# A change to a kernel

A Trainium2 kernel in Tile for eight cores. Each change is traced through the code before it is run; then its result is given, and at the end why.

## The inputs

From the reference program:

~~~python
kernel_name = 'mk_prb_d1_jaxref_r8_c2dca7'
_drawn_inputs = setup_float32
def setup_float32(seed: int=0):
    np.random.seed(seed)
    _w = jnp.asarray
    def _L0_attn_setup():
        import math
        import jax, jax.numpy as jnp
        import numpy as np
        B, S, D, H = (1, 256, 256, 16)
        HD = D // H
        SCALE = HD ** (-0.5)
        EPS = 1e-05
        def _layernorm(y, w, b):
            mu = jnp.mean(y, -1, keepdims=True)
            var = jnp.mean((y - mu) ** 2, -1, keepdims=True)
            return (y - mu) * jax.lax.rsqrt(var + EPS) * w + b
        key = jax.random.key(0)
        ks = jax.random.split(key, 8)
        std = D ** (-0.5)
        return {'x': jax.random.normal(ks[0], (B, S, D), jnp.float32), 'wq': jax.random.normal(ks[1], (D, D), jnp.float32) * std, 'wk': jax.random.normal(ks[2], (D, D), jnp.float32) * std, 'wv': jax.random.normal(ks[3], (D, D), jnp.float32) * std, 'wg': jax.random.normal(ks[4], (D, D), jnp.float32) * std, 'wo': jax.random.normal(ks[5], (D, D), jnp.float32) * std, 'ln_w': jnp.ones((D,), jnp.float32), 'ln_b': jnp.zeros((D,), jnp.float32)}
    _L0_attn_in = _L0_attn_setup()
    def _L0_ffn_setup():
        import jax, jax.numpy as jnp
        import numpy as np
        B, S, H = (1, 64, 256)
        I = 192
        E = 32
        K = 4
        SCALE = 1.8
        key = jax.random.key(0)
        ks = jax.random.split(key, 9)
        init = lambda k, shape: jax.random.normal(k, shape, jnp.float32) * (1.0 / np.sqrt(shape[-1]))
        return {'x': jax.random.normal(ks[0], (B, S, H), jnp.float32), 'router_w': init(ks[1], (E, H)), 'router_b': jnp.zeros((E,), jnp.float32), 'gate_w': init(ks[2], (E, I, H)), 'up_w': init(ks[3], (E, I, H)), 'down_w': init(ks[4], (E, H, I)), 'shared_gate_w': init(ks[5], (I, H)), 'shared_up_w': init(ks[6], (I, H)), 'shared_down_w': init(ks[7], (H, I))}
    _L0_ffn_in = _L0_ffn_setup()
    _d = {'L0_attn_x': _L0_attn_in['x'], 'L0_attn_wq': _L0_attn_in['wq'], 'L0_attn_wk': _L0_attn_in['wk'], 'L0_attn_wv': _L0_attn_in['wv'], 'L0_attn_wg': _L0_attn_in['wg'], 'L0_attn_wo': _L0_attn_in['wo'], 'L0_attn_ln_w': _L0_attn_in['ln_w'], 'L0_attn_ln_b': _L0_attn_in['ln_b'], 'L0_ffn_router_w': _L0_ffn_in['router_w'], 'L0_ffn_router_b': _L0_ffn_in['router_b'], 'L0_ffn_gate_w': _L0_ffn_in['gate_w'], 'L0_ffn_up_w': _L0_ffn_in['up_w'], 'L0_ffn_down_w': _L0_ffn_in['down_w'], 'L0_ffn_shared_gate_w': _L0_ffn_in['shared_gate_w'], 'L0_ffn_shared_up_w': _L0_ffn_in['shared_up_w'], 'L0_ffn_shared_down_w': _L0_ffn_in['shared_down_w']}
    _x0 = _d['L0_attn_x']
    _d['L0_attn_x'] = jax.random.normal(jax.random.fold_in(jax.random.key(0), 1), (2, 512, 256), dtype=_x0.dtype)
    del _x0
    return _d
def setup_float32(seed=0):
    import zlib
    import numpy as np
    out = dict(_drawn_inputs(seed))
    spreads = {'L0_attn_ln_w': (1.0, 0.2), 'L0_attn_ln_b': (0.0, 0.1), 'L0_ffn_router_b': (0.0, 0.1)}
    factors = {}
    for name, (base, spread) in spreads.items():
        noise = np.random.default_rng([zlib.crc32(name.encode()), seed]).standard_normal(out[name].shape)
        drawn = base * np.exp(spread * noise) if base else spread * noise
        out[name] = jnp.asarray(drawn.astype(out[name].dtype))
    for name, factor in factors.items():
        out[name] = (out[name] * factor).astype(out[name].dtype)
    return out
def setup_inputs():
    return {k: jnp.asarray(v).astype(jnp.bfloat16) for k, v in setup_float32(0).items()}
~~~

## The kernel

This version passes the check below.

~~~python
import math
from contextlib import ExitStack
import numpy as np
import ml_dtypes
import concourse.bass as bass
from concourse import mybir
BF = mybir.dt.bfloat16
F32 = mybir.dt.float32
I32 = mybir.dt.int32
ACT = mybir.ActivationFunctionType
ALU = mybir.AluOpType
SH = ("core_a", "core_b", "hbm")
GROUP = [list(range(8))]
NE, CAP, EPS = 32, 32, 1e-5
ENG = {getattr(mybir.EngineType, n) for n in ("PE", "Activation", "DVE", "Pool", "SP")}
def input_shard_spec():
    return {
        "L0_ffn_gate_w": (SH, None, None),
        "L0_ffn_up_w": (SH, None, None),
        "L0_ffn_down_w": (SH, None, None),
    }
def _consts():
    p = np.arange(128)
    tri = (p[:, None] < p[None, :]).astype(np.float32)
    causal = (p[:, None] <= p[None, :]).astype(np.float32)
    ident = np.eye(128, dtype=np.float32)
    iota1 = np.broadcast_to(np.arange(CAP, dtype=np.float32) - 256.0, (128, CAP))
    blk = (p[:, None] // 16 == p[None, :] // 16).astype(np.float32)
    lin = np.linspace(np.float32(math.log(1 / 32)), np.float32(math.log(1 / 64)), 16)
    gam = 1.0 - np.exp(lin.astype(np.float64))
    t = np.arange(128)
    dq = np.zeros((128, 2, 128))
    dke = np.zeros((128, 2, 128))
    dko = np.zeros((128, 2, 128))
    for m in range(2):
        h = (m * 128 + p) // 16
        g = gam[h][:, None]
        dq[:, m] = g ** t[None, :] * 0.25
        dk = g ** (-t[None, :].astype(np.float64))
        ev = (h % 2 == 0)[:, None]
        dke[:, m] = dk * ev
        dko[:, m] = dk * (~ev)
    first = np.concatenate([tri - 256.0 * ident, iota1], 1)
    dv = gam[None, :] ** (128.0 - p[:, None])
    second = np.concatenate(
        [causal, blk, dq.reshape(128, 256), dke.reshape(128, 256), dko.reshape(128, 256), dv], 1
    )
    cf = np.zeros((8, 8, 16, 16, 16))
    for r in range(8):
        for i in range(r % 4):
            for d in range(16):
                cf[r, r // 4 * 4 + i, d, :, d] = gam ** (128.0 * (r % 4 - i - 1))
    bf = ml_dtypes.bfloat16
    return first.astype(bf), second.astype(bf), cf.reshape(8, 128, 256).astype(bf)
def kernel(tc, ins, outs):
    nc = tc.nc
    c1, c2, dwn = _consts()
    consts = [nc.inline_tensor(c, name=n) for c, n in ((c1, "kc_first"), (c2, "kc_second"), (dwn, "kc_prev"))]
    with (
        tc.sbuf_pool(name="sb", bufs=1) as sb,
        tc.psum_pool(name="pp", bufs=7) as pp,
        tc.psum_pool(name="pf", bufs=1) as pf,
        tc.manual_schedule(engines=ENG),
        ExitStack() as stack,
    ):
        _body(tc, nc, ins, outs, consts, sb, pp, pf, stack)
def _body(tc, nc, ins, outs, consts, sb, pp, pf, stack):
    x = ins["L0_attn_x"].rearrange("b s d -> (b s) d")
    out = outs[0].rearrange("b s d -> (b s) d")
    c1d, c2d, dwd = consts
    def T(shape, dt=BF, name=None):
        return sb.tile(shape, dt, name=name)
    def PS(dt=F32):
        return pp.tile([128, 512 if dt == F32 else 1024], dt, name="ps", tag="ps")
    def V(out, in0, in1, op):
        return nc.vector.tensor_tensor(out=out, in0=in0, in1=in1, op=op)
    mm, tp_ = nc.tensor.matmul, nc.tensor.transpose
    xs = T([128, 8, 256], name="xs")
    xr = x.rearrange("(n p) d -> p n d", p=128)
    rw = T([NE, 256], name="rw")
    bb = T([128, NE], name="bb")
    k1 = T([128, 128 + CAP], name="k1")
    gu = T([128, 2, 2, 768], name="gu")
    dA = T([128, 1024], name="dA")
    dB = T([128, 1024], name="dB")
    wg = T([128, 2, 256], name="wg")
    wo = T([128, 2, 256], name="wo")
    wn = T([128, 3, 2, 256], name="wn")
    def ldx(eng, a):
        eng.dma_start(out=xs[:, a:a + 2, :], in_=xr[:, a:a + 2, :])
    def ldw(eng, i, n):
        eng.dma_start(out=wn[:, i], in_=ins["L0_attn_" + n].rearrange("(b p) d -> p b d", p=128))
    epst = T([128, 1], F32, name="epst")
    nc.vector.memset(epst[:], EPS)
    nones = T([128, 128], name="nones")
    nc.vector.memset(nones[:], -1.0 / 256)
    fin = pf.tile([128, 256], F32, name="fin")
    def keep_warm(n):
        for _ in range(n):
            mm(fin[:, 0:128], lhsT=nones[:], rhs=nones[:], start=True, stop=True)
    keep_warm(2)
    pid_p = nc.tensor.partition_id()
    pid_v = nc.vector.partition_id()
    wA = T([128, 2, NE], name="wA")
    wB = T([128, 2, NE], F32, name="wB")
    wC = T([128, 2, NE], name="wC")
    wD = T([128, 2, NE], name="wD")
    warm = T([128, 1], F32, name="warm")
    k2 = T([128, 1040], name="k2")
    causal, blkm = k2[:, 0:128], k2[:, 128:256]
    dq, dke, dko, dv = k2[:, 256:512], k2[:, 512:768], k2[:, 768:1024], k2[:, 1024:1040]
    cf = T([128, 256], name="cf")
    sgn = T([96, 2, 2, 256], name="sgn")
    sdn = T([128, 2, 192], name="sdn")
    lnn = T([128, 2, 2], name="lnn")
    lnf = T([128, 2, 2], F32, name="lnf")
    tri, iota1 = k1[:, 0:128], k1[:, 128:128 + CAP]
    ldx(nc.sync, 0)
    ldx(nc.scalar, 2)
    nc.scalar.activation(out=warm[:], in_=epst[:], func=ACT.Silu)
    ldx(nc.sync, 4)
    ldx(nc.gpsimd, 6)
    nc.scalar.dma_start(out=rw[:], in_=ins["L0_ffn_router_w"][:, :])
    nc.sync.dma_start(out=k1[:], in_=c1d[:, :])
    nc.sync.dma_start(out=bb[:], in_=ins["L0_ffn_router_b"][:].partition_broadcast(128))
    ldw(nc.scalar, 0, "wq")
    tr = nc.sync.dma_start_transpose
    tr(out=gu[:, 1], in_=ins["L0_ffn_gate_w"].rearrange("e i h -> (e i) h"))
    tr(out=gu[:, 0], in_=ins["L0_ffn_up_w"].rearrange("e i h -> (e i) h"))
    dwr = ins["L0_ffn_down_w"].rearrange("e h i -> (e h) i")
    tr(out=dA[:].unsqueeze(1), in_=dwr[:, 0:128])
    tr(out=dB[:].unsqueeze(1), in_=dwr[:, 64:192])
    tr(out=wg[:], in_=ins["L0_attn_wg"][:, :])
    tr(out=wo[:], in_=ins["L0_attn_wo"][:, :])
    nc.sync.dma_start(out=sdn[:], in_=ins["L0_ffn_shared_down_w"].rearrange("(b p) i -> p b i", p=128))
    nc.sync.dma_start(out=lnn[:, 0], in_=ins["L0_attn_ln_w"].rearrange("(m p) -> p m", p=128), allow_slow_non_contiguous=True)
    nc.sync.dma_start(out=lnn[:, 1], in_=ins["L0_attn_ln_b"].rearrange("(m p) -> p m", p=128), allow_slow_non_contiguous=True)
    ones = T([128, 128], name="ones")
    nc.gpsimd.memset(ones[:], 1.0)
    ident = T([128, 128], name="ident")
    nc.gpsimd.affine_select(out=ident[:], in_=ones[:], pattern=[[-1, 128]], compare_op=ALU.is_equal, fill=0.0, base=0, channel_multiplier=1)
    ident = ident[:]
    nhalf = T([128, 4], F32, name="nhalf")
    nc.gpsimd.memset(nhalf[:], -0.5)
    ldw(nc.gpsimd, 1, "wk")
    ldw(nc.gpsimd, 2, "wv")
    nc.gpsimd.dma_start(out=sgn[:, 0], in_=ins["L0_ffn_shared_gate_w"].rearrange("(b p) d -> p b d", p=96))
    nc.gpsimd.dma_start(out=sgn[:, 1], in_=ins["L0_ffn_shared_up_w"].rearrange("(b p) d -> p b d", p=96))
    pid_g = nc.gpsimd.partition_id()
    hA = T([128, 4, 2, 128], name="hA")
    hB = T([128, 4, 2, 128], name="hB")
    nc.vector.memset(hB[0:64].rearrange("p e c s -> p (e c s)"), 0.0)
    xT = T([128, 2, 2, 512], name="xT")
    st = T([128, 8, 6], F32, name="st")
    mv = T([128, 8, 2], F32, name="mv")
    std = T([128, 8], F32, name="std")
    rstd = T([128, 8], F32, name="rstd")
    nmr = T([128, 8], F32, name="nmr")
    zs = T([128, 8, NE], F32, name="zs")
    m8 = T([128, 8, 8], F32, name="m8")
    mk = T([128, 8, NE], name="mk")
    disp = T([128, 8, 4, CAP], name="disp")
    xn = T([128, 8, 256], name="xn")
    poss = {}
    wqkv = T([128, 2, 768], name="wqkv")
    wq, wkv = wqkv[:, :, 0:256], wqkv[:, :, 256:768]
    lgs = {}
    rtb = {}
    def router_w_t0():
        rtb[1] = rt = PS(BF)
        for k in range(2):
            tp_(rt[:, k * NE:(k + 1) * NE], rw[:, k * 128:(k + 1) * 128], ident[0:NE, 0:NE])
    def router_w_t1():
        nc.vector.tensor_copy(wA[:].rearrange("p k e -> p (k e)"), rtb[1][:, 0:2 * NE])
    def router_w_b():
        wb = PS()
        for i in range(2):
            for k in range(2):
                mm(wb[:, i * NE:(i + 1) * NE], lhsT=nones[:], rhs=wA[:, k, :], start=k == 0, stop=k == 1)
        rtb[0] = wb
    def router_w_c():
        V(wB[:].rearrange("p k e -> p (k e)"), rtb[0][:, 0:2 * NE], wA[:].rearrange("p k e -> p (k e)"), ALU.add)
    def router_w_d():
        nc.scalar.copy(wC[:], wB[:])
    def router_w_e():
        V(wD[:], wB[:], wC[:], ALU.subtract)
    txs = {}
    def x_transpose(hf):
        tx = PS(BF)
        for k in range(2):
            for j in range(4):
                tp_(tx[:, (k * 4 + j) * 128:(k * 4 + j + 1) * 128], xs[:, hf * 4 + j, k * 128:(k + 1) * 128], ident)
        txs[hf] = tx
    def x_evac(hf):
        nc.scalar.copy(xT[:, hf].rearrange("p k t -> p (k t)"), txs[hf][:])
    def bn(j):
        nc.vector.bn_stats(out=st[:, j, :], in_=xs[:, j, :])
    def ag(j):
        nc.vector.bn_aggr(out=mv[:, j, :], in_=st[:, j, :])
    def rstdev(hf):
        j0 = hf * 4
        nc.vector.tensor_scalar(out=std[:, j0:j0 + 4], in0=mv[:, j0:j0 + 4, 1], scalar1=EPS, scalar2=None, op0=ALU.add)
        nc.gpsimd.tensor_tensor(out=rstd[:, j0:j0 + 4], in0=std[:, j0:j0 + 4], in1=nhalf[:], op=ALU.pow)
    def logits(hf):
        lg = PS()
        for j in range(4):
            for i, w in enumerate((wC, wD)):
                for k in range(2):
                    mm(lg[:, j * NE:(j + 1) * NE], lhsT=xT[:, hf, k, j * 128:(j + 1) * 128], rhs=w[:, k, :],
                       start=(i == 0 and k == 0), stop=(i == 1 and k == 1))
        lgs[hf] = lg
    def norm_coef(hf):
        j0 = hf * 4
        nc.vector.scalar_tensor_tensor(out=nmr[:, j0:j0 + 4], in0=mv[:, j0:j0 + 4, 0], scalar=-1.0, in1=rstd[:, j0:j0 + 4], op0=ALU.mult, op1=ALU.mult)
    def norm_act(j):
        nc.scalar.activation(out=xn[:, j, :], in_=xs[:, j, :], func=ACT.Identity, scale=rstd[:, j:j + 1], bias=nmr[:, j:j + 1])
    def norm_pool(j):
        nc.gpsimd.tensor_scalar(out=xn[:, j, :], in0=xs[:, j, :], scalar1=rstd[:, j:j + 1], scalar2=nmr[:, j:j + 1], op0=ALU.mult, op1=ALU.add)
    def zh(hf):
        return zs[:, hf * 4:hf * 4 + 4, :]
    def z_scale(hf):
        V(zh(hf), lgs[hf][:, 0:4 * NE].rearrange("p (j e) -> p j e", e=NE), rstd[:, hf * 4:hf * 4 + 4].unsqueeze(2).to_broadcast([128, 4, NE]), ALU.mult)
    def z_bias(hf):
        V(zh(hf), zh(hf), bb[:].unsqueeze(1).to_broadcast([128, 4, NE]), ALU.add)
    def z_max(hf):
        for j in range(hf * 4, hf * 4 + 4):
            nc.vector.max(out=m8[:, j, :], in_=zs[:, j, :])
    def z_mask(hf):
        V(mk[:, hf * 4:hf * 4 + 4], zh(hf), m8[:, hf * 4:hf * 4 + 4, 3:4].to_broadcast([128, 4, NE]), ALU.is_ge)
        positions(hf)
    def positions(hf):
        poss[hf] = PS()
        mm(poss[hf][:, 0:128], lhsT=tri, rhs=mk[:, hf * 4:hf * 4 + 4].rearrange("p j e -> p (j e)"), start=True, stop=True)
    def dispatch(hf, slots, cs=(0, 1)):
        j0 = hf * 4
        p3 = poss[hf][:, 0:128].rearrange("p (j e) -> p j e", e=NE)
        for c in cs:
            V(disp[:, j0 + 2 * c:j0 + 2 * c + 2],
              p3[:, 2 * c:2 * c + 2, bass.ds(pid_v * 4, 4)].unsqueeze(3).to_broadcast([128, 2, 4, CAP]),
              slots.unsqueeze(1).unsqueeze(1).to_broadcast([128, 2, 4, CAP]), ALU.is_equal)
    xTa = T([128, 2, 128], name="xTa")
    lo = T([128, NE], F32, name="lo")
    mo8 = T([128, 8], F32, name="mo8")
    pmo = T([128, NE], name="pmo")
    th = T([128, NE], F32, name="th")
    den = T([128, NE], F32, name="den")
    ex = T([128, NE], F32, name="ex")
    exm = T([128, NE], F32, name="exm")
    ssum = T([128, 1], F32, name="ssum")
    rsum = T([128, 1], F32, name="rsum")
    cmb = T([128, NE], name="cmb")
    po = T([128, 8, 8, 16], name="po")
    pw = T([128, 8, 8, 16], name="pw")
    pwT = T([128, 8, 128], name="pwT")
    def combine_a(pmp):
        nc.vector.tensor_copy(lo[:].unsqueeze(1), zs[:, bass.ds(pid_v, 1), :])
        nc.vector.tensor_copy(pmo[:], pmp[:, 0:NE])
        nc.vector.max(out=mo8[:], in_=lo[:])
        nc.vector.tensor_scalar(out=lo[:], in0=lo[:], scalar1=mo8[:, 0:1], scalar2=None, op0=ALU.subtract)
    def bc4(a, e):
        return a[:].rearrange("p (r e) -> p e r", e=4)[:, e].unsqueeze(1).unsqueeze(3).to_broadcast([128, 2, 8, 16])
    def combine_po(es, slots):
        io = slots.rearrange("p (ch a) -> p ch a", a=16).unsqueeze(2).to_broadcast([128, 2, 8, 16])
        for e in es:
            nc.vector.tensor_tensor(out=po[:, e * 2:e * 2 + 2], in0=bc4(pmo, e), in1=io, op=ALU.is_equal)
    def combine_pw(es):
        for e in es:
            nc.gpsimd.tensor_tensor(out=pw[:, e * 2:e * 2 + 2], in0=po[:, e * 2:e * 2 + 2], in1=bc4(cmb, e), op=ALU.mult)
    def combine_th():
        nc.scalar.activation(out=th[:], in_=lo[:], func=ACT.Tanh, scale=0.5)
    def combine_1():
        nc.vector.tensor_scalar(out=den[:], in0=th[:], scalar1=-1.0, scalar2=1.0, op0=ALU.mult, op1=ALU.add)
    def combine_2():
        nc.vector.reciprocal(den[:], den[:])
    def combine_3():
        nc.vector.scalar_tensor_tensor(out=ex[:], in0=th[:], scalar=1.0, in1=den[:], op0=ALU.add, op1=ALU.mult)
    def combine_4():
        nc.vector.scalar_tensor_tensor(out=exm[:], in0=pmo[:], scalar=0.0, in1=ex[:], op0=ALU.is_lt, op1=ALU.mult, accum_out=ssum[:])
    def combine_5():
        nc.vector.reciprocal(rsum[:], ssum[:])
    def combine_6():
        nc.vector.tensor_scalar(out=cmb[:], in0=exm[:], scalar1=rsum[:], scalar2=1.8, op0=ALU.mult, op1=ALU.mult)
    def combine_t(half):
        pt = PS(BF)
        for i in range(4):
            tp_(pt[:, i * 128:(i + 1) * 128], pw[:, half * 4 + i].rearrange("p r a -> p (r a)"), ident)
        nc.scalar.copy(pwT[:, half * 4:half * 4 + 4].rearrange("p b t -> p (b t)"), pt[:, 0:512])
    sgu = T([128, 2, 2, 2, 96], name="sgu")
    sd = T([96, 2, 256], name="sd")
    sA = T([96, 256], name="sA")
    hs = T([96, 256], name="hs")
    wts = {}
    def shared_w():
        wts[2] = wt = PS(BF)
        for k in range(2):
            for q in range(2):
                for i in range(2):
                    n = (k * 2 + q) * 2 + i
                    tp_(wt[:, n * 96:(n + 1) * 96], sgn[:, q, i, k * 128:(k + 1) * 128], ident[0:96, 0:96])
    def shared_w_copy():
        nc.scalar.copy(sgu[:].rearrange("p k q b i -> p (k q b i)"), wts[2][:, 0:768])
    def shared_d():
        wt = PS(BF)
        for i in range(2):
            for h in range(2):
                tp_(wt[0:96, (i * 2 + h) * 128:(i * 2 + h + 1) * 128], sdn[:, h, i * 96:(i + 1) * 96], ident)
        nc.scalar.copy(sd[:].rearrange("p b h -> p (b h)"), wt[0:96, 0:512])
    def shared_x():
        psg = PS()
        for q in range(2):
            for i in range(2):
                n = q * 2 + i
                for k in range(2):
                    mm(psg[0:96, n * 128:(n + 1) * 128], lhsT=sgu[:, k, q, i, :], rhs=xTa[:, k, :], start=k == 0, stop=k == 1)
        nc.scalar.activation(out=sA[:], in_=psg[0:96, 0:256], func=ACT.Silu)
        V(hs[:], sA[:], psg[0:96, 256:512], ALU.mult)
    ghi = T([128, 2, 4, 128], name="ghi")
    xg = T([128, 2, 4, 8, CAP], name="xg")
    def gather(hf, engines):
        for h in range(2):
            g = PS()
            for j in range(4):
                mm(g[:, j * 128:j * 128 + 128], lhsT=xn[:, hf * 4 + j, h * 128:(h + 1) * 128],
                   rhs=disp[:, hf * 4 + j].rearrange("p e c -> p (e c)"), start=True, stop=True)
            dst = xg[:, h, :, hf * 4:hf * 4 + 4, :].rearrange("p e j c -> p j e c")
            src = g[:].rearrange("p (j e c) -> p j e c", j=4, e=4)
            if engines[h] == "v":
                nc.vector.tensor_copy(dst, src)
            else:
                nc.scalar.copy(dst, src)
    qs = T([128, 256], name="qs")
    ke = T([128, 256], name="ke")
    ko = T([128, 256], name="ko")
    gT = T([128, 256], name="gT")
    kv = T([128, 512], name="kv")
    vo = kv[:, 256:512]
    kp = T([128, 256], name="kp")
    sst = T([16, 256], name="sst")
    rst = T([128, 256], name="rst")
    kk = T([128, 256], name="kk")
    au = T([128, 2, 512], name="au")
    ss = T([128, 2, 128], name="ss")
    at = T([128, 4, 4, 128], name="at")
    def att_qk():
        qk = PS()
        for q, w in enumerate((wq, wkv)):
            for m in range(2):
                for k in range(2):
                    mm(qk[:, q * 256 + m * 128:q * 256 + m * 128 + 128], lhsT=w[:, k, m * 128:(m + 1) * 128], rhs=xTa[:, k, :], start=k == 0, stop=k == 1)
        return qk
    def att_k(qk):
        nc.scalar.copy(kk[:], qk[:, 256:512])
        nc.gpsimd.tensor_tensor(out=ke[:], in0=kk[:], in1=dke, op=ALU.mult)
        nc.gpsimd.tensor_tensor(out=ko[:], in0=kk[:], in1=dko, op=ALU.mult)
    def att_qs(qk):
        V(qs[:], qk[:, 0:256], dq, ALU.mult)
    def att_g():
        pv = PS()
        for m in range(2):
            for k in range(2):
                mm(pv[:, m * 128:(m + 1) * 128], lhsT=wg[:, k, m * 128:(m + 1) * 128], rhs=xTa[:, k, :], start=k == 0, stop=k == 1)
        nc.scalar.activation(out=gT[:], in_=pv[:, 0:256], func=ACT.Silu)
    def att_kv():
        pk = PS()
        for k in range(2):
            mm(pk[:], lhsT=xTa[:, k, :], rhs=wkv[:, k, :], start=k == 0, stop=k == 1)
        nc.scalar.copy(kv[:], pk[:])
        nc.gpsimd.tensor_tensor(
            out=kp[:].rearrange("p (h d) -> p h d", d=16), in0=kv[:, 0:256].rearrange("p (h d) -> p h d", d=16),
            in1=dv.unsqueeze(2).to_broadcast([128, 16, 16]), op=ALU.mult,
        )
    def att_state_own():
        pS = PS()
        for h in range(16):
            c = slice(h * 16, h * 16 + 16)
            mm(pS[0:16, c], lhsT=kp[:, c], rhs=kv[:, 256 + h * 16:272 + h * 16], start=True, stop=True)
        nc.scalar.copy(sst[:], pS[0:16, 0:256])
        inc = cc.remote_dma_broadcast_einops(rst[:], sst[:], remote_sem=cc.sems[2], repeat="R p f -> S (R p) f")
        cc.wait_inc(cc.sems[2], inc, acquire=[rst[:]])
    def att_state():
        pS = PS()
        for m in range(2):
            c = slice(m * 128, (m + 1) * 128)
            mm(pS[:, c], lhsT=cf[:, c], rhs=rst[:, c], start=True, stop=True)
        V(ss[:], pS[:, 0:256].rearrange("p (m t) -> p m t", m=2), blkm.unsqueeze(1).to_broadcast([128, 2, 128]), ALU.mult)
    def att_score(b):
        sc = PS()
        for m in range(2):
            for par, kx in enumerate((ke, ko)):
                n = m * 2 + par
                mm(sc[:, n * 128:(n + 1) * 128], lhsT=kx[b * 32:(b + 1) * 32, m * 128:(m + 1) * 128],
                   rhs=qs[b * 32:(b + 1) * 32, m * 128:(m + 1) * 128], start=True, stop=True)
        cb = causal.unsqueeze(1).to_broadcast([128, 4, 128])
        if b < 2:
            V(at[:, b], sc[:].rearrange("p (n t) -> p n t", n=4), cb, ALU.mult)
        else:
            nc.scalar.copy(au[:, b - 2], sc[:])
            nc.gpsimd.tensor_tensor(out=at[:, b], in0=au[:, b - 2].rearrange("p (n t) -> p n t", n=4), in1=cb, op=ALU.mult)
    yst = T([128, 2, 6], F32, name="yst")
    ymv = T([128, 2], F32, name="ymv")
    yv = T([128, 1], F32, name="yv")
    yr = T([128, 1], F32, name="yr")
    yn = T([128, 256], name="yn")
    zT = T([128, 256], name="zT")
    gw = T([128, 256], name="gw")
    gb = T([128, 256], name="gb")
    def att_gate_w():
        nc.gpsimd.tensor_tensor(
            out=gw[:].rearrange("p (m t) -> p m t", m=2), in0=gT[:].rearrange("p (m t) -> p m t", m=2),
            in1=lnf[:, 0].unsqueeze(2).to_broadcast([128, 2, 128]), op=ALU.mult,
        )
    def att_gate_b():
        for m in range(2):
            c = slice(m * 128, (m + 1) * 128)
            nc.scalar.activation(out=gb[:, c], in_=gT[:, c], func=ACT.Copy, scale=lnf[:, 1, m:m + 1])
    def att_out_a():
        y = PS()
        for m in range(2):
            mm(y[:, m * 128:(m + 1) * 128], lhsT=qs[:, m * 128:(m + 1) * 128], rhs=ss[:, m, :], start=True, stop=False)
            for hh in range(8):
                h = m * 8 + hh
                mm(y[:, h * 16:(h + 1) * 16], lhsT=at[:, hh // 2, m * 2 + hh % 2, :], rhs=vo[:, h * 16:(h + 1) * 16], start=False, stop=hh == 7)
        nc.vector.bn_stats(out=yst[:, 0, :], in_=y[:, 0:256])
        nc.vector.bn_aggr(out=ymv[:], in_=yst[:, 0, :])
        nc.vector.tensor_scalar(out=yn[:], in0=y[:, 0:256], scalar1=ymv[:, 0:1], scalar2=None, op0=ALU.subtract)
        nc.vector.tensor_scalar(out=yv[:], in0=ymv[:, 1:2], scalar1=EPS, scalar2=None, op0=ALU.add)
        nc.gpsimd.tensor_tensor(out=yr[:], in0=yv[:], in1=nhalf[:, 0:1], op=ALU.pow)
    def att_out_b():
        ty = PS(BF)
        for m in range(2):
            tp_(ty[:, m * 128:(m + 1) * 128], yn[:, m * 128:(m + 1) * 128], ident)
        V(zT[:], ty[:, 0:256], gw[:], ALU.mult)
    def w_transpose(k):
        wts[k] = wt = PS(BF)
        for i in range(6):
            tp_(wt[:, i * 128:(i + 1) * 128], wn[:, i // 2, i % 2, k * 128:(k + 1) * 128], ident)
    def w_copy(k):
        nc.scalar.copy(wqkv[:, k, :], wts[k][:, 0:768])
    keep_warm(12)
    x_transpose(0)
    router_w_t0()
    keep_warm(6)
    for j in (0, 1):
        bn(j)
    ag(0)
    ag(1)
    bn(2)
    bn(3)
    ag(2)
    ag(3)
    rstdev(0)
    router_w_t1()
    router_w_b()
    x_transpose(1)
    bn(4)
    router_w_c()
    x_evac(0)
    router_w_d()
    x_evac(1)
    nc.gpsimd.dma_start(out=k2[:], in_=c2d[:, :])
    bn(5)
    router_w_e()
    norm_coef(0)
    norm_pool(0)
    bn(6)
    bn(7)
    for j in (4, 5, 6, 7):
        ag(j)
    rstdev(1)
    keep_warm(4)
    norm_act(1)
    norm_act(3)
    logits(0)
    logits(1)
    w_transpose(0)
    w_copy(0)
    shared_w()
    w_transpose(1)
    z_scale(0)
    z_bias(0)
    z_max(0)
    z_scale(1)
    norm_coef(1)
    norm_act(7)
    shared_w_copy()
    w_copy(1)
    z_mask(0)
    z_bias(1)
    norm_pool(2)
    norm_pool(4)
    norm_pool(5)
    norm_pool(6)
    z_max(1)
    keep_warm(8)
    dispatch(0, iota1, (0,))
    z_mask(1)
    dispatch(0, iota1, (1,))
    pmp = PS()
    mm(pmp[:, 0:NE], lhsT=tri, rhs=mk[:, bass.ds(pid_p, 1), :].rearrange("p j e -> p (j e)"), start=True, stop=True)
    for q in (1, 0):
        nc.gpsimd.tensor_copy(ghi[:, :, :, q * 64:(q + 1) * 64], gu[:, q].rearrange("p k (e i) -> p k e i", e=4)[:, :, :, 128:192])
    nc.gpsimd.dma_start(out=cf[:].unsqueeze(1), in_=dwd[bass.ds(pid_g, 1), :, :].rearrange("c p f -> p c f"))
    dispatch(1, iota1)
    gather(0, "aa")
    tp = PS(BF)
    for k in range(2):
        tp_(tp[:, k * 128:(k + 1) * 128], xn[:, bass.ds(pid_p, 1), k * 128:(k + 1) * 128], ident)
    nc.vector.tensor_copy(xTa[:].rearrange("p k t -> p (k t)"), tp[:, 0:256])
    gather(1, "va")
    combine_a(pmp)
    qk = att_qk()
    att_k(qk)
    combine_th()
    recv = T([128, 8, 256], name="recv")
    og = T([128, 8, 256], name="og")
    more = [T([128, 8, 256], name=f"recv{r}") for r in range(1, 4)]
    ys = T([128, 8, 256], name="ys")
    s1 = T([128, 4, 512], name="s1")
    def gateup(e, between=()):
        rhs = [xg[:, k, e].rearrange("p j c -> p (j c)") for k in range(2)]
        pga = PS()
        pup = PS()
        for k in range(2):
            mm(pga[:, 0:256], lhsT=gu[:, 1, k, e * 192:e * 192 + 128], rhs=rhs[k], start=k == 0, stop=k == 1)
        for k in range(2):
            mm(pga[:, 256:512], lhsT=ghi[:, k, e, :], rhs=rhs[k], start=k == 0, stop=k == 1)
        for k in range(2):
            mm(pup[:, 0:256], lhsT=gu[:, 0, k, e * 192:e * 192 + 128], rhs=rhs[k], start=k == 0, stop=k == 1)
        nc.scalar.activation(out=s1[:, e, :], in_=pga[:], func=ACT.Silu)
        for f in between:
            f()
        for hx, s, pu, lo in ((hB, s1[64:128, e, 256:512], pga[0:64, 256:512], 64), (hA, s1[:, e, 0:256], pup[:, 0:256], 0)):
            V(hx[lo:128, e].rearrange("p ch (j a) -> p j ch a", a=16),
              s.rearrange("p (j ch a) -> p j ch a", ch=2, a=16),
              pu.rearrange("p (j ch a) -> p j ch a", ch=2, a=16), ALU.mult)
    def down(e):
        py = PS()
        for ch in range(2):
            o = py[:, ch * 256:(ch + 1) * 256]
            mm(o, lhsT=hA[:, e, ch, :], rhs=dA[:, e * 256:(e + 1) * 256], start=True, stop=False)
            mm(o, lhsT=hB[:, e, ch, :], rhs=dB[:, e * 256:(e + 1) * 256], start=False, stop=True)
        dst = ys[:, e * 2:e * 2 + 2, :].rearrange("p b f -> p (b f)")
        nc.scalar.copy(dst, py[:])
    def send(sem, src, dst):
        inc = cc.remote_dma_broadcast_einops(dst, src, remote_sem=sem, rearrange="R (S a) b f -> S (R a) b f")
        cc.wait_inc(sem, inc, acquire=[dst])
    cnt = T([1, 1], I32, name="cnt")
    def count():
        pc = PS()
        mm(pc[0:1, 0:256], lhsT=ones[:, 0:1], rhs=mk[:].rearrange("p j e -> p (j e)"), start=True, stop=True)
        nc.vector.reduce_max(cnt[:], pc[0:1, 0:256], axis=mybir.AxisListType.X)
    cc = stack.enter_context(tc.collective(replica_groups=GROUP, shared_outs=[recv[:], og[:], rst[:], *(m[:] for m in more)], sems=10))
    att_qs(qk)
    combine_1()
    combine_po((0,), iota1)
    combine_2()
    gateup(0)
    att_kv()
    combine_3()
    combine_po((1,), iota1)
    combine_4()
    gateup(1)
    down(0)
    for b in (2, 3, 0, 1):
        if b == 0:
            combine_po((2,), iota1)
            combine_5()
            combine_po((3,), iota1)
            combine_6()
        att_score(b)
    nc.gpsimd.tensor_copy(lnf[:], lnn[:])
    gateup(2)
    att_state_own()
    count()
    down(1)
    send(cc.sems[0], ys[:, 0:4, :], recv[:, 0:4, :])
    gateup(3, (att_state,))
    combine_pw((0, 1))
    shared_d()
    att_g()
    att_gate_w()
    combine_pw((2, 3))
    down(2)
    att_gate_b()
    att_out_a()
    down(3)
    send(cc.sems[1], ys[:, 4:8, :], recv[:, 4:8, :])
    shared_x()
    combine_t(0)
    att_out_b()
    combine_t(1)
    many = nc.values_load(
        cnt[0:1, 0:1], engines=sorted(ENG, key=str), min_val=0, max_val=128,
        skip_runtime_bounds_check_because="a tile has 128 tokens",
    )
    got = PS()
    out_rows = got[:, 0:256]
    for m in range(2):
        mm(out_rows, lhsT=gb[:, m * 128:(m + 1) * 128], rhs=wo[:, m, :], start=m == 0, stop=False)
    pz = PS()
    for m in range(2):
        mm(pz[:, 0:256], lhsT=zT[:, m * 128:(m + 1) * 128], rhs=wo[:, m, :], start=m == 0, stop=m == 1)
    part = T([128, 256], F32, name="part")
    nc.vector.scalar_tensor_tensor(out=part[:].unsqueeze(1), in0=pz[:, 0:256].unsqueeze(1), scalar=yr[:], in1=xs[:, bass.ds(pid_v, 1), :], op0=ALU.mult, op1=ALU.add)
    def routed(ps, src, bs, first):
        for b in bs:
            mm(ps[:, 0:256], lhsT=pwT[:, b, :], rhs=src[:, b, :], start=first and b == 0, stop=b == 7)
    for i in range(2):
        mm(out_rows, lhsT=hs[:, i * 128:(i + 1) * 128], rhs=sd[:, i, :], start=False, stop=False)
    routed(got, recv, range(4), False)
    routed(got, recv, range(4, 8), False)
    ob = T([128, 256], name="ob")
    extra = T([128, 256], F32, name="extra")
    slots = T([128, CAP], name="slots")
    V(ob[:], part[:], got[:, 0:256], ALU.add)
    V(extra[:], part[:], got[:, 0:256], ALU.add)
    def finish():
        rows = [slice(c * 32, c * 32 + 32) for c in range(4)]
        for q, sem in zip(rows, cc.sems[6:]):
            inc = cc.remote_dma_broadcast_einops(og[q], ob[q], remote_sem=sem, repeat="R p f -> S p R f")
            cc.wait_inc(sem, inc, acquire=[og[q]])
        for c, q in enumerate(rows):
            (nc.scalar if c % 2 else nc.sync).dma_start(out=out.rearrange("(n p) d -> p n d", p=128)[q], in_=og[q])
    def another_round(r):
        nc.vector.tensor_scalar(out=slots[:], in0=iota1, scalar1=float(r * CAP), scalar2=None, op0=ALU.add)
        for hf in range(2):
            positions(hf)
            dispatch(hf, slots[:])
            gather(hf, "va")
        for e in range(4):
            gateup(e)
            down(e)
        send(cc.sems[2 + r], ys[:], more[r - 1][:])
        combine_po(range(4), slots[:])
        combine_pw(range(4))
        combine_t(0)
        combine_t(1)
        ps = PS()
        routed(ps, more[r - 1], range(8), True)
        V(extra[:], extra[:], ps[:, 0:256], ALU.add)
    with tc.If(many <= CAP) as fits:
        cc.rebase()
        finish()
    with fits.Else():
        cc.rebase()
        another_round(1)
        with tc.If(many > 2 * CAP):
            another_round(2)
            another_round(3)
        nc.vector.tensor_copy(ob[:], extra[:])
        finish()
    stack.close()
~~~

## The check

Each version is built for the chip and then run in the instruction-level simulator with its race detector on. The run must end, and the outputs must be finite and agree with the reference within bounds. A version can fail by a data race, a semaphore race, a deadlock, NaN or inf, wrong values, a read of memory that it has not written, or a refusal by the build. The simulator fills memory that was never written with NaN and refuses most reads of bytes that still belong to an earlier tile. Tile gives a tile its slot at its first write; tiles of one tag take their slots in the order in which the code first writes them, while other ready work may be reordered; a deadlock over slots is found when the kernel is built.

## Change 1, to the kernel above

~~~diff
--- before.py
+++ after.py
@@ -124,15 +124,16 @@
     nc.sync.dma_start(out=k1[:], in_=c1d[:, :])
     nc.sync.dma_start(out=bb[:], in_=ins["L0_ffn_router_b"][:].partition_broadcast(128))
     ldw(nc.scalar, 0, "wq")
+    nc.sync.dma_start(out=sdn[:], in_=ins["L0_ffn_shared_down_w"].rearrange("(b p) i -> p b i", p=128))
     tr = nc.sync.dma_start_transpose
     tr(out=gu[:, 1], in_=ins["L0_ffn_gate_w"].rearrange("e i h -> (e i) h"))
     tr(out=gu[:, 0], in_=ins["L0_ffn_up_w"].rearrange("e i h -> (e i) h"))
     dwr = ins["L0_ffn_down_w"].rearrange("e h i -> (e h) i")
     tr(out=dA[:].unsqueeze(1), in_=dwr[:, 0:128])
-    tr(out=dB[:].unsqueeze(1), in_=dwr[:, 64:192])
+    for p in (64, 0):
+        tr(out=dB[p:p + 64].unsqueeze(1), in_=dwr[:, 128:192])
     tr(out=wg[:], in_=ins["L0_attn_wg"][:, :])
     tr(out=wo[:], in_=ins["L0_attn_wo"][:, :])
-    nc.sync.dma_start(out=sdn[:], in_=ins["L0_ffn_shared_down_w"].rearrange("(b p) i -> p b i", p=128))
     nc.sync.dma_start(out=lnn[:, 0], in_=ins["L0_attn_ln_w"].rearrange("(m p) -> p m", p=128), allow_slow_non_contiguous=True)
     nc.sync.dma_start(out=lnn[:, 1], in_=ins["L0_attn_ln_b"].rearrange("(m p) -> p m", p=128), allow_slow_non_contiguous=True)
     ones = T([128, 128], name="ones")
@@ -148,8 +149,7 @@
     nc.gpsimd.dma_start(out=sgn[:, 1], in_=ins["L0_ffn_shared_up_w"].rearrange("(b p) d -> p b d", p=96))
     pid_g = nc.gpsimd.partition_id()
     hA = T([128, 4, 2, 128], name="hA")
-    hB = T([128, 4, 2, 128], name="hB")
-    nc.vector.memset(hB[0:64].rearrange("p e c s -> p (e c s)"), 0.0)
+    hB = T([128, 4, 128], name="hB")
     xT = T([128, 2, 2, 512], name="xT")
     st = T([128, 8, 6], F32, name="st")
     mv = T([128, 8, 2], F32, name="mv")
@@ -300,11 +300,12 @@
     def shared_w_copy():
         nc.scalar.copy(sgu[:].rearrange("p k q b i -> p (k q b i)"), wts[2][:, 0:768])
     def shared_d():
-        wt = PS(BF)
+        wts[3] = wt = PS(BF)
         for i in range(2):
             for h in range(2):
                 tp_(wt[0:96, (i * 2 + h) * 128:(i * 2 + h + 1) * 128], sdn[:, h, i * 96:(i + 1) * 96], ident)
-        nc.scalar.copy(sd[:].rearrange("p b h -> p (b h)"), wt[0:96, 0:512])
+    def shared_d_copy():
+        nc.scalar.copy(sd[:].rearrange("p b h -> p (b h)"), wts[3][0:96, 0:512])
     def shared_x():
         psg = PS()
         for q in range(2):
@@ -476,6 +477,7 @@
     w_copy(0)
     shared_w()
     w_transpose(1)
+    shared_d()
     z_scale(0)
     z_bias(0)
     z_max(0)
@@ -529,16 +531,21 @@
         nc.scalar.activation(out=s1[:, e, :], in_=pga[:], func=ACT.Silu)
         for f in between:
             f()
-        for hx, s, pu, lo in ((hB, s1[64:128, e, 256:512], pga[0:64, 256:512], 64), (hA, s1[:, e, 0:256], pup[:, 0:256], 0)):
-            V(hx[lo:128, e].rearrange("p ch (j a) -> p j ch a", a=16),
-              s.rearrange("p (j ch a) -> p j ch a", ch=2, a=16),
-              pu.rearrange("p (j ch a) -> p j ch a", ch=2, a=16), ALU.mult)
+        for ch, lo in ((0, 64), (1, 0)):
+            V(hB[lo:lo + 64, e].rearrange("p (j a) -> p j a", a=16),
+              s1[64:128, e, 256:512].rearrange("p (j ch a) -> p j ch a", ch=2, a=16)[:, :, ch],
+              pga[0:64, 256:512].rearrange("p (j ch a) -> p j ch a", ch=2, a=16)[:, :, ch], ALU.mult)
+        V(hA[:, e].rearrange("p ch (j a) -> p j ch a", a=16),
+          s1[:, e, 0:256].rearrange("p (j ch a) -> p j ch a", ch=2, a=16),
+          pup[:, 0:256].rearrange("p (j ch a) -> p j ch a", ch=2, a=16), ALU.mult)
     def down(e):
         py = PS()
         for ch in range(2):
             o = py[:, ch * 256:(ch + 1) * 256]
-            mm(o, lhsT=hA[:, e, ch, :], rhs=dA[:, e * 256:(e + 1) * 256], start=True, stop=False)
-            mm(o, lhsT=hB[:, e, ch, :], rhs=dB[:, e * 256:(e + 1) * 256], start=False, stop=True)
+            mm(o, lhsT=hA[:, e, ch, :], rhs=dA[:, e * 256:(e + 1) * 256], start=ch == 0, stop=False)
+        for ch, lo in ((0, 64), (1, 0)):
+            o = py[:, ch * 256:(ch + 1) * 256]
+            mm(o, lhsT=hB[lo:lo + 64, e, :], rhs=dB[lo:lo + 64, e * 256:(e + 1) * 256], start=False, stop=ch == 1)
         dst = ys[:, e * 2:e * 2 + 2, :].rearrange("p b f -> p (b f)")
         nc.scalar.copy(dst, py[:])
     def send(sem, src, dst):
@@ -555,6 +562,7 @@
     combine_po((0,), iota1)
     combine_2()
     gateup(0)
+    shared_d_copy()
     att_kv()
     combine_3()
     combine_po((1,), iota1)
@@ -576,7 +584,6 @@
     send(cc.sems[0], ys[:, 0:4, :], recv[:, 0:4, :])
     gateup(3, (att_state,))
     combine_pw((0, 1))
-    shared_d()
     att_g()
     att_gate_w()
     combine_pw((2, 3))
~~~

### Trace

1. Hunks in diff order.
 - The load of `sdn` on the sync queue moves ahead of the transposes.
 - `dB` is filled by two transposes of `dwr[:, 128:192]`, into partitions 64-127 and 0-63. Before, one transpose of columns 64:192 filled it.
 - `hB` shrinks from [128,4,2,128] to [128,4,128], and its memset of partitions 0-63 goes.
 - `shared_d` keeps its PSUM tile in `wts[3]`, and the copy becomes `shared_d_copy`.
 - `shared_d()` moves to after `w_transpose(1)`, and its copy to after `gateup(0)`.
 - `gateup` writes `hB` per `ch`: ch 0 at partitions 64-127, ch 1 at 0-63.
 - `down` sets `start` only for ch 0 of the `hA` matmuls, then issues two matmuls of 64 rows at row starts 64 and 0.

2. `sdn`: its tile is allocated before the moved line and has one writer. It is read only by the transposes in `shared_d`, for which Tile makes the wait. Closed.

3. `dB`: is a 64-column transpose legal?
 - The source is [1024, 64], the destination [64, 1, 1024], bf16, with 64 partitions, a multiple of 16.
 - The Trainium skill's DMA page says that for DRAM inputs with a free dimension below 128 software can fall back to a rearranged access pattern, inefficient but working.
 - As single-element runs, 64 partitions over 16 engines give 4 × 1024 = 4096 per engine, far below 65,535.
 - Whether this builder takes that fallback in this call is not shown; a refusal remains a minor possibility.
 - All transposes stay on the sync queue, so there is still one transposing stream.

4. `hB` without the memset: is every byte read also written?
 - For each e, `((0, 64), (1, 0))` writes `hB[64:128, e]` and `hB[0:64, e]`, all 128 columns each.
 - `down(e)` reads exactly `hB[64:128, e, :]` for ch 0 and `hB[0:64, e, :]` for ch 1. No unwritten byte is read.

5. Shapes and values of the new products.
 - The output is [64, 8, 16]. The `s1` slice is [64, 8, 2, 16] indexed at `ch`, so [64, 8, 16], and the `pga` slice is alike.
 - `ghi` has up in columns 0-63 and gate in 64-127. Thus `pga[0:64, 256:512]` is up and `s1[64:128, e, 256:512]` is silu of gate.
 - Row r on either half stands for i = 128 + r, and both halves of `dB` hold that same i in row r. The arithmetic agrees.
 - There is one SBUF input and one PSUM input, so the VectorE rule on two SBUF inputs in different quadrants does not arise. The engine's limit of one PSUM tensor input is kept.

6. `shared_d` holds a PSUM slot for longer. Do seven slots suffice?
 - After it, the PE stream first writes poss 0, poss 1, `pmp`, two gather tiles, `tp`, two gather tiles, `qk`, `pga` and `pup` before `shared_d_copy` is reached: eleven tiles.
 - A strict ring of seven would make the second half of this list wait on a copy that stands behind them. However, slots come from a free pool, so the question is how many are live.
 - Around `gather(1, "va")` the live ones are `wts[3]`, `pmp` and two gather tiles, with poss 1 already consumed by `dispatch(1, iota1)`: four or five.
 - At `gateup(0)` they are `wts[3]`, `qk`, `pga` and `pup`; `qk` is released by `att_k` and `att_qs`, neither of which needs `pup`. That stays below seven with no cycle.

7. `shared_d_copy` writes `sd` on ScalarE after the silu of `gateup(0)`. The first reader is `rhs=sd[:, i, :]` near the end. Key 3 of `wts` is used by nobody else. Closed by that order and Tile's dependency.

8. `down`, accumulation flags.
 - `py` is one 2 KiB bank: ch 0 takes fp32 columns 0-255, ch 1 columns 256-511.
 - The ch 0 `hA` matmul with start clears the bits of the whole bank in all four quadrants and writes its columns.
 - The ch 1 `hA` matmul without start finds its bits clear and overwrites. Both `hB` matmuls then find set bits and add. The PSUM page gives exactly this idiom of one start per bank with disjoint columns, so the values would be right if the writes do not collide.

9. `down`, row tiles. The two last matmuls are
 `mm(o, lhsT=hB[lo:lo + 64, e, :], rhs=dB[lo:lo + 64, ...])`, first with lo = 64, then lo = 0.
 - The row position follows the operands' start partitions, so the first occupies array rows 64-127 and the second rows 0-63. These are different row tiles of one tiling mode.
 - Each output covers 128 partitions, so each writes all four quadrants of the bank `py`, in different columns.
 - Can both be in flight? The TensorE page says matmuls in distinct row groups run concurrently, starting about 4 ns apart. At 256 columns each, nearly the whole of both would overlap.
 - The PSUM page states that different row tiles may not access one bank at the same time, that software must order them, and that two such writes into one bank × quadrant raise the collision. Disjoint columns do not help.

10. Does anything order the pair?
 - Both are on the PE queue, next to each other. There is no wait, and no instruction of another engine lies between them.
 - Tile gives two TensorE instructions queue order only, which does not suffice across row tiles; one cure is to give each row tile its own PSUM tile.
 - Matmuls in program order start and finish in order, yet that still lets them overlap.
 - For e = 0, the `hA` matmul of ch 1 spans all rows, so it conflicts with both and is not the issue. The lo = 64 and lo = 0 pair is exposed. The same pair recurs for e = 1, 2 and 3, and in `another_round`.

11. Comparison with other partial-row matmuls: `att_score(b)` uses 32 rows at `b * 32`, but each b takes its own `PS()`, and within one bank all four matmuls share one row tile. The old `down` used 128 rows everywhere. The shared bank across row tiles is therefore new with this change.

12. Weighing. Addresses, initialisation, slots and accumulation bits hold on the printed lines. The 64-column transpose is an uncertainty at build time. The definite fault is the adjacent pair of `hB` matmuls in every `down`: two row tiles writing the bank of `py` with nothing to keep them apart. The forecast is a PSUM bank conflict reported as a data race, first at `down(0)`; the doubt is how strictly the check models row-tile overlap.

Verdict before the run: it fails with a data race (chance of passing: 24 in 100).

### Result

The version failed with a data race.

~~~text
concourse.bass_interp.WorkerRaceCondition: Worker process crashed during simulation: 1 (exit code 1), 2 (exit code 1), 3 (exit code 1), 4 (exit code 1), 5 (exit code 1), 6 (exit code 1), 7 (exit code 1), 8 (exit code 1)
Worker 1 raised bass_rust.PsumBankConflict: PSUM bank conflict (core 0): PE WRITE(ps_500) and the earlier PE WRITE(ps_500) both use PSUM bank 3, partitions 0-31, and nothing orders them: the earlier instruction is PE instruction #312 and engine PE is only synchronized with PE instructions through #290. PSUM collision: two Tensor Engine matmuls from different row tiles (stationary operands at SBUF partitions 64 and 0, tiling mode 64x128) write the same PSUM bank quadrant (partitions 0-127 and 0-127) without ordering. The PE array runs different row tiles of one tiling mode concurrently; on trn2 [cut]
Prior Instruction I-503 :  PE Matmult wait:S[DMAHW3_88]>=32 out=[dt.float32@ps_500_set:[[512, 128], [1, 256]]] in=[dt.bfloat16@dB_111_set+65536:[[1024, 64], [1, 256]], dt.bfloat16@hB_169_set+32768:[[512, 64], [1, 128]]] start_tensor_calc=False stop_tensor_calc=False tile_size=(64, 128) tile_position=(64, 0) ldweights=False  update:S[PE_88]++1 layer=timed_kernel
Current Instruction I-504 :  PE Matmult wait:S[DMAHW4_88]>=32 out=[dt.float32@ps_500_set+256:[[512, 128], [1, 256]]] in=[dt.bfloat16@dB_111_set:[[1024, 64], [1, 256]], dt.bfloat16@hB_169_set:[[512, 64], [1, 128]]] start_tensor_calc=False stop_tensor_calc=True tile_size=(64, 128) tile_position=(0, 0) ldweights=False  update:S[PE_88]++1 layer=timed_kernel
Prior Instruction Traceback:
File "kernel.py", line 66, in kernel
_body(tc, nc, ins, outs, consts, sb, pp, pf, stack)
File "kernel.py", line 571, in _body
down(0)
File "kernel.py", line 548, in down
mm(o, lhsT=hB[lo:lo + 64, e, :], rhs=dB[lo:lo + 64, e * 
~~~

## Trying a fix

Steps 9 and 10 found this fault: I-503 and I-504 are the lo = 64 and lo = 0 `hB` matmuls of `down(0)`, both writing ps_500, bank 3, at columns 0 and 256. The repair gives each `ch` its own PSUM tile.

~~~diff
--- before.py
+++ after.py
@@ -540,13 +540,11 @@
           pup[:, 0:256].rearrange("p (j ch a) -> p j ch a", ch=2, a=16), ALU.mult)
     def down(e):
-        py = PS()
+        pys = [PS(), PS()]
         for ch in range(2):
-            o = py[:, ch * 256:(ch + 1) * 256]
-            mm(o, lhsT=hA[:, e, ch, :], rhs=dA[:, e * 256:(e + 1) * 256], start=ch == 0, stop=False)
+            mm(pys[ch][:, 0:256], lhsT=hA[:, e, ch, :], rhs=dA[:, e * 256:(e + 1) * 256], start=True, stop=False)
         for ch, lo in ((0, 64), (1, 0)):
-            o = py[:, ch * 256:(ch + 1) * 256]
-            mm(o, lhsT=hB[lo:lo + 64, e, :], rhs=dB[lo:lo + 64, e * 256:(e + 1) * 256], start=False, stop=ch == 1)
-        dst = ys[:, e * 2:e * 2 + 2, :].rearrange("p b f -> p (b f)")
-        nc.scalar.copy(dst, py[:])
+            mm(pys[ch][:, 0:256], lhsT=hB[lo:lo + 64, e, :], rhs=dB[lo:lo + 64, e * 256:(e + 1) * 256], start=False, stop=True)
+        for ch in range(2):
+            nc.scalar.copy(ys[:, e * 2 + ch, :], pys[ch][:, 0:256])
     def send(sem, src, dst):
         inc = cc.remote_dma_broadcast_einops(dst, src, remote_sem=sem, rearrange="R (S a) b f -> S (R a) b f")
~~~

Two live tiles never share a bank, so the row tiles at 64 and 0 write apart in every `down`, including `another_round`. Each group starts and stops in its own bank. `down` holds two of seven slots and both copies release them before the next `gateup`, so no slot cycle appears. Block `e * 2 + ch` keeps its old rows. The remaining risk is a hidden fault in the values of the 64-column transposes. Chance of passing: 88 in 100.

The patched version passed the check.

The pass confirms that separate banks free the pair of the conflict, and it settles the forecast's doubt about the 64-column transposes as far as the check compares values; the patched version was not run on a chip. The patch cures the fault and adds no order between the two row tiles. It gives up the single tile and single copy per `down`.

## Why change 1 failed

The deciding rule is on the Trainium skill's PSUM page: different row tiles must not access one PSUM bank at the same time, and software must order them. That page measured error 1004 for such writes at 4 or more fp32 columns; here there are 256, so the same error is to be expected on a chip (not run). Before the change every matmul of `down` took 128 rows, so no two row tiles met.

The trace in hindsight. The forecast of the trace was right. Steps 9 and 10 decided it, and step 12 placed it at `down(0)`, as the traceback does.

Step 10 has one false phrase, "There is no wait": I-504 carries `wait:S[DMAHW4_88]>=32` and I-503 `wait:S[DMAHW3_88]>=32`. These are waits on DMA counts and neither orders the pair, so the finding stands.

Step 6 recounts to eleven tiles as stated; it omits the earlier stretch of two logits tiles and four transpose tiles, six within seven.

Step 3's doubt whether the build would refuse the 64-column transpose is settled: the program was built, and the patched version passed with both transposes in place. Which form the builder gave them is not shown. Step 12's doubt about how strictly the check models row tiles is settled too. The run of the patched version showed no second fault.

To carry over. When matmuls take operands of fewer rows at different start partitions, as after this split of the contraction (64 and 0), check that row tiles which can overlap do not write one PSUM bank and quadrant: give them different banks, or order the second after the first has completed. Disjoint columns and PE queue order do not protect them.
